# Expert-tile order split into three parts, with earlier loads and stores for the last two batches' results

A Trainium2 kernel in raw Bass, reviewed for correctness before it was run.

## The reference

~~~python
import numpy as np
import jax
import jax.numpy as jnp
def _softmax(x, axis=-1):
    return jax.nn.softmax(x, axis=axis)
def _gelu(x):
    return jax.nn.gelu(x, approximate=True)
def _silu(x):
    return jax.nn.silu(x)
def _sigmoid(x):
    return jax.nn.sigmoid(x)
def _layernorm(x, axis=-1, eps=1e-05):
    m = jnp.mean(x, axis=axis, keepdims=True)
    v = jnp.var(x, axis=axis, keepdims=True)
    return (x - m) / jnp.sqrt(v + eps)
def _scatter_add(tgt, idx, src, axis=0):
    return tgt.at[idx].add(src)
def _segment_sum(src, seg, n):
    return jax.ops.segment_sum(src, seg, n)
kernel_name = 'mk_seq_postln_d1_jaxref_r8_d602ba'
def setup_inputs(seed: int=0):
    np.random.seed(seed)
    _w = jnp.asarray
    def _L0_attn_setup():
        import jax, jax.numpy as jnp
        import numpy as np
        DIM = 128
        N_HEADS = 16
        B, T = (2, 256)
        key = jax.random.key(seed)
        ks = jax.random.split(key, 9)
        s = 1.0 / np.sqrt(DIM)
        return {'x': jax.random.normal(ks[0], (B, T, DIM), dtype=jnp.float32), 'Wq': jax.random.normal(ks[1], (DIM, DIM), dtype=jnp.float32) * s, 'bq': jnp.zeros((DIM,), dtype=jnp.float32), 'Wk': jax.random.normal(ks[2], (DIM, DIM), dtype=jnp.float32) * s, 'bk': jnp.zeros((DIM,), dtype=jnp.float32), 'Wv': jax.random.normal(ks[3], (DIM, DIM), dtype=jnp.float32) * s, 'bv': jnp.zeros((DIM,), dtype=jnp.float32), 'Wo': jax.random.normal(ks[4], (DIM, DIM), dtype=jnp.float32) * s, 'bo': jnp.zeros((DIM,), dtype=jnp.float32)}
    _L0_attn_in = _L0_attn_setup()
    def _L0_ffn_setup():
        import jax, jax.numpy as jnp
        import numpy as np
        B, S, D, E, F = (2, 128, 128, 14, 256)
        key = jax.random.key(seed)
        k0, k1, k2, k3 = jax.random.split(key, 4)
        h = jax.random.normal(k0, (B, S, D), jnp.float32)
        gate_w = jax.random.normal(k1, (E, D), jnp.float32) * 0.02
        w1 = jax.random.normal(k2, (E, D, F), jnp.float32) * (1.0 / np.sqrt(D).astype(np.float32))
        b1 = jnp.zeros((E, F), jnp.float32)
        w2 = jax.random.normal(k3, (E, F, D), jnp.float32) * (1.0 / np.sqrt(F).astype(np.float32))
        b2 = jnp.zeros((E, D), jnp.float32)
        return {'h': h, 'gate_w': gate_w, 'w1': w1, 'b1': b1, 'w2': w2, 'b2': b2}
    _L0_ffn_in = _L0_ffn_setup()
    _d = {'L0_attn_x': _L0_attn_in['x'], 'L0_attn_Wq': _L0_attn_in['Wq'], 'L0_attn_bq': _L0_attn_in['bq'], 'L0_attn_Wk': _L0_attn_in['Wk'], 'L0_attn_bk': _L0_attn_in['bk'], 'L0_attn_Wv': _L0_attn_in['Wv'], 'L0_attn_bv': _L0_attn_in['bv'], 'L0_attn_Wo': _L0_attn_in['Wo'], 'L0_attn_bo': _L0_attn_in['bo'], 'L0_ffn_gate_w': _L0_ffn_in['gate_w'], 'L0_ffn_w1': _L0_ffn_in['w1'], 'L0_ffn_b1': _L0_ffn_in['b1'], 'L0_ffn_w2': _L0_ffn_in['w2'], 'L0_ffn_b2': _L0_ffn_in['b2']}
    _x0 = _d['L0_attn_x']
    _d['L0_attn_x'] = jax.random.normal(jax.random.fold_in(jax.random.key(seed), 1), (8, 512, 128), dtype=_x0.dtype)
    del _x0
    return _d
def reference(L0_attn_x, L0_attn_Wq, L0_attn_bq, L0_attn_Wk, L0_attn_bk, L0_attn_Wv, L0_attn_bv, L0_attn_Wo, L0_attn_bo, L0_ffn_gate_w, L0_ffn_w1, L0_ffn_b1, L0_ffn_w2, L0_ffn_b2):
    def _L0_attn_ref(x, Wq, bq, Wk, bk, Wv, bv, Wo, bo):
        import jax, jax.numpy as jnp
        import numpy as np
        DIM = 128
        N_HEADS = 16
        B, T = (2, 256)
        Bv, Tv, d = x.shape
        n = N_HEADS
        hd = d // n
        Q = x @ Wq.T + bq
        K = x @ Wk.T + bk
        V = x @ Wv.T + bv
        Q = Q.reshape(Bv, Tv, n, hd).transpose(0, 2, 1, 3)
        K = K.reshape(Bv, Tv, n, hd).transpose(0, 2, 1, 3)
        V = V.reshape(Bv, Tv, n, hd).transpose(0, 2, 1, 3)
        scale = 1.0 / jnp.sqrt(jnp.asarray(d, dtype=x.dtype))
        scores = jnp.einsum('bnqd,bnkd->bnqk', Q, K) * scale
        causal = jnp.tril(jnp.ones((Tv, Tv), dtype=bool))
        scores = jnp.where(causal, scores, jnp.asarray(-jnp.inf, dtype=scores.dtype))
        attn = jax.nn.softmax(scores, axis=-1)
        out = jnp.einsum('bnqk,bnkd->bnqd', attn, V)
        out = out.transpose(0, 2, 1, 3).reshape(Bv, Tv, d)
        return out @ Wo.T + bo
    def _L0_ffn_ref(h, gate_w, w1, b1, w2, b2):
        import jax, jax.numpy as jnp
        import numpy as np
        B, S, D, E, F = (2, 128, 128, 14, 256)
        Bb, Ss, Dd = h.shape
        x = h.reshape(Bb * Ss, Dd)
        logits = x @ gate_w.T
        probs = jax.nn.softmax(logits, axis=-1)
        top2_p, top2_i = jax.lax.top_k(probs, 2)
        w = top2_p / jnp.maximum(top2_p.sum(-1, keepdims=True), 1e-10)
        hh = jnp.einsum('nd,edf->nef', x, w1) + b1
        hh = jax.nn.gelu(hh, approximate=False)
        all_out = jnp.einsum('nef,efd->ned', hh, w2) + b2
        n = jnp.arange(x.shape[0])
        out0 = all_out[n, top2_i[:, 0]]
        out1 = all_out[n, top2_i[:, 1]]
        moe_out = w[:, 0:1] * out0 + w[:, 1:2] * out1
        result = jnp.clip(x + moe_out, -100.0, 100.0).reshape(Bb, Ss, Dd)
        return result
    x = L0_attn_x
    x = _layernorm(x + _L0_attn_ref(x, L0_attn_Wq, L0_attn_bq, L0_attn_Wk, L0_attn_bk, L0_attn_Wv, L0_attn_bv, L0_attn_Wo, L0_attn_bo), axis=-1)
    x = _layernorm(x + _L0_ffn_ref(x, L0_ffn_gate_w, L0_ffn_w1, L0_ffn_b1, L0_ffn_w2, L0_ffn_b2), axis=-1)
    return x
_drawn_inputs = setup_inputs
def setup_inputs(seed=0):
    import zlib
    import numpy as np
    out = dict(_drawn_inputs(seed))
    spreads = {'L0_attn_bq': (0.0, 0.63),
     'L0_attn_bk': (0.0, 0.8),
     'L0_attn_bv': (0.0, 0.1),
     'L0_attn_bo': (0.0, 0.1),
     'L0_ffn_b1': (0.0, 0.348),
     'L0_ffn_b2': (0.0, 0.1)}
    factors = {}
    for name, (base, spread) in spreads.items():
        noise = np.random.default_rng([zlib.crc32(name.encode()), seed]).standard_normal(out[name].shape)
        drawn = base * np.exp(spread * noise) if base else spread * noise
        out[name] = jnp.asarray(drawn.astype(out[name].dtype))
    for name, factor in factors.items():
        out[name] = (out[name] * factor).astype(out[name].dtype)
    return out
~~~

## The kernel before

This version passed the check below.

Parts that the change does not touch are left out, as marked.

~~~python
from contextlib import ExitStack
import concourse.bass as bass
from concourse import mybir
ALU = mybir.AluOpType
ACT = mybir.ActivationFunctionType
AX = mybir.AxisListType
F32 = mybir.dt.float32
F32R = mybir.dt.float32r
BF16 = mybir.dt.bfloat16
I32 = mybir.dt.int32
def post_ln_attention_moe(nc, x, xT, WqT, bq, WkT, bk, WvT, bv, WoT, bo, gateT, w1, b1T, w2, b2, out):
    B, T, D = x.shape
    P = 128
    H = 16
    HD = D // H
    NQ = T // P
    NG = H // 4
    E, _, F = w1.shape
    FC = F // P
    NTOK = B * T
    TILES = NTOK // P
    TOPK = 2
    REG = NTOK + P
    ROW = D + 4
    DUMP = E * REG
    STEP = 16
    HLAG, YLAG = 2, 4
    RING = 4
    LOOK = 4
    WR = 8
    ADD_LAG = 4
    B1_AT, W2_AT, B2_AT, WCOLS = F, F + FC, 2 * F + FC, 2 * F + FC + D
    FIN = 4
    LEFT, LINKS = 2, 6
    NT = NTOK * TOPK // P + E - 1
    KNOWN = B - 2
    FULL = 32
    PARTS = 2 * E
    SETTLED = (KNOWN * T * TOPK + E * (P - 1)) // P
    assert FULL <= (KNOWN * T * TOPK - E * (P - 1)) // P
    SCALE = 1.0 / float(D) ** 0.5
    EPS = 1e-5
    NEG = -1e30
    NBANK = 10
    NUNIT = 5
    EB = NQ * E
    with ExitStack() as ctx:
        def sb(name, shape, dt=F32):
            return ctx.enter_context(nc.sbuf_tensor(name, shape, dt))
        def sem(name):
            return ctx.enter_context(nc.semaphore(name))
        dq = nc.dram_tensor("dq", [H, HD, 8, T], BF16).ap()
        dk = nc.dram_tensor("dk", [2, H, HD, 8, T], BF16).ap()
        xs_dram = nc.dram_tensor("xs_dram", [DUMP + P, ROW], F32).ap()
        o_dram = nc.dram_tensor("o_dram", [TOPK * NTOK, D], F32).ap()
# ... lines 56 to 62 left out
        DG = D + E
# ... lines 64 to 72 left out
        PER = NQ * TOPK * D
# ... lines 74 to 85 left out
        TB = T // 32
# ... lines 87 to 141 left out
        PICK = 8
        PICKS = ((0, 1, 2), (0, 2), (0, 4), (0,))
        PICK_OF = {("q", 1): (0, 0), ("q", 2): (1, 3), ("q", 3): (3, 4), ("k", 1): (0, 2), ("k", 2): (2, 1), ("k", 3): (3, 0)}
# ... lines 145 to 165 left out
        psum = ctx.enter_context(nc.psum_tensor("psum", [P, 8, T], F32))
# ... lines 167 to 170 left out
        S = {n: sem(n) for n in """
# ... lines 172 to 186 left out
        ITEMS = ("ot", "q", "k", "va", "vb", "on", "woa", "wob", "rk")
# ... lines 188 to 195 left out
        MISC = {
# ... lines 197 to 199 left out
        PART_STEP = 2
        UNIT_AT = {1: 0, 3: 1, 5: 2, 7: 3, 9: 4}
        STRIP = 32
        TWO = 2 * STRIP
        UNIT_PARTS = ([(7, 0)], [(6, 0), (0, 7 * TWO)], [(5, 0), (1, 6 * TWO)], [(4, 0), (2, 5 * TWO)], [(3, 0)])
        PV_AT = {4: (0,), 8: (1, 3, 2)}
        PV_LAST = {6: (0,), 9: (1, 3, 2)}
        PV_MASKS = {0: 4, 1: 4, 3: 5, 2: 6}
        PV_EXPS = {0: 7, 1: 9, 3: 9, 2: 10}
        OT_AT = (0, 8, -1)
        OT_LAST = (1, 0, -2)
        FOLD_AT = {0: 0, 3: 1, 6: 2}
        SHARED_AT = {(1, 4): "woa", (1, 6): "wob", (3, 9): "rk"}
        STATS_AT = {(1, 5): (0, 1), (1, 7): (2, 3)}
        AGGR_AT = (1, 8)
        LOGITS_AT = (2, 2)
        LN_AT = {(2, 6): (0, 1), (2, 8): (2, 3)}
        TOP_AT = {(2, 4): (0,), (2, 6): (1,), (2, 8): (2,), (3, 1): (3,), (3, 2): (4,), (3, 4): (5,), (3, 6): (6,)}
        RANK_AT = {(0, 1): (0,), (0, 3): (1,), (0, 5): (2,)}
        NTOP = 11
        LAST = {
# ... lines 221 to 228 left out
        TABLE_AT = ((2, 6), (3, 0), (3, 7), (3, 8))
        BIAS_AT = (0, 3)
        IDS_AT = (0, 4)
        OFFSET_AT = (2, 1)
        SCATTER_AT = {(0, 1): (0, 1), (1, 0): (2,), (1, 1): (3,), (2, 0): (4, 5), (2, 1): (6, 7)}
# ... lines 234 to 249 left out
        ORDER = sorted(MISC)
# ... lines 251 to 265 left out
        def lookup(engine, row, top, j):
            at = j if j < FULL else j - FULL
            _, found = nc.values_load_multi_w_load_instructions(
                tile_ei[j >= FULL][row:row + 1, at:at + LOOK], engines=(engine,), min_val=0, max_val=top,
                skip_runtime_bounds_check_because="the table's entries are clamped as they are made")
            return found
# ... lines 272 to 278 left out
        def lags(engine, j):
            return (1, 2) if j < TAIL_STEPS[engine] else (HLAG, YLAG)
        def late(engine, j, n):
            first = j - lags(engine, j)[n]
            return first if j < TAIL_STEPS[engine] or first >= TAIL_STEPS[engine] - (1, 2)[n] else -1
        TAIL = {
            "pe": {(0, 5): (0, 1), (0, 7): (2,), (0, 9): (3,), (1, 0): (4, 5), (1, 4): (6,),
                   (1, 6): (7, 8, 9, 10, 11)},
            "act": {(0, 5): (0, 1, 2, 3), (1, 0): (4, 5), (1, 4): (6, 7, 8), (2, 4): (9, 10), (3, 2): (11,)},
            "dve": {(0, 9): (4,), (1, 1): (5, 6), (1, 5): (7,), (1, 9): (8,), (2, 5): (9,), (2, 9): (10,),
                    (3, 3): (11,), (3, 7): (12,)}}
        DVE_AHEAD = 4
        SPREADS = ((0, 1), (2, 3), (4, 5))
        TAIL_STEPS = {"pe": 12, "act": 12, "dve": 13}
        TABLE_STEP = 13
        TAKE_STEP = 16
        OUT_AHEAD = 4
        OUT_FIRST = 9
        FIRST_STEPS = 17
        TAB_STEPS = 13
        DIAG_FROM = 14
        def tile_live(j, count=NT):
            return 0 <= j < count
        def seg(g, j):
            h = g % 2
            at = {0: h * T, 1: 2 * T + h * T, 3: 2 * T + h * T + 3 * P, 2: 4 * T + h * 2 * P}[j]
            return at, T - P * j
        def pad_rows(eng, engine, first, end):
            eng.wait_ge(S["free_known"], 1)
# ... lines 308 to 314 left out
        def _(sp):
# ... lines 316 to 384 left out
            def load_tiles(first, end):
                for j in range(first, end):
                    if (j - first) % LOOK == 0:
                        found = lookup(mybir.EngineType.SP, 1, DUMP, j)
                    if j >= STEP:
                        sp.wait_ge(y_scattered[j % STEP], 16 * (j // STEP))
                    sp.dma_start(xs[:, j % STEP, :], xs_dram[bass.ds(found[(j - first) % LOOK], P), :]
                                 ).then_inc(xs_loaded[j % STEP], 16)
            def body(b, odd):
                for c in range(NG):
# ... lines 395 to 427 left out
                    if c == 0 and b == B:
                        sp.wait_ge(S["tables_ready"], 1)
                        for parity in range(2):
                            sp.wait_ge(scattered[parity], KNOWN // 2 * NQ * TOPK * 16)
                        load_tiles(0, STEP)
                    if c == 2 and live(b - 1):
# ... lines 434 to 439 left out
            batches(body)
            load_tiles(STEP, STEP + OUT_FIRST)
            pad_rows(sp, mybir.EngineType.SP, 0, E // 2)
            pad_rows(sp, mybir.EngineType.SP, E // 2, E)
            sp.dma_start(xs_dram[DUMP:DUMP + P, :], pad[:]).then_inc(S["padded"], 16)
            load_tiles(STEP + OUT_FIRST, FULL)
            sp.wait_ge(S["padded"], 16 * (E + 1))
            for parity in range(2):
                sp.wait_ge(scattered[parity], B // 2 * NQ * TOPK * 16)
            sp.wait_ge(S["tables_ready"], 2)
            load_tiles(FULL, NT)
            def load_results(q):
                sp.dma_start(fin_o(q).rearrange("p i k d -> p (i k) d"),
                             o_dram[q * T * TOPK:(q + 1) * T * TOPK, :].rearrange("(p r) d -> p r d", p=P)
                             ).then_inc(o_loaded[q], 16)
            def store_results(q, rows):
                sp.dma_start(out[q].rearrange("(i p) d -> p i d", p=P)[:, rows[0]:rows[-1] + 1, :],
                             xr[:, q * T:(q + 1) * T].rearrange("p (i d) -> p i d", i=NQ)[:, rows[0]:rows[-1] + 1, :]
                             ).then_inc(out_stored, 16)
            for n in range(STEP):
                sp.wait_ge(y_scattered[n], 16 * -(-(SETTLED - n) // STEP))
            sp.wait_ge(S["pv_filled"], NG * B)
            for q in range(KNOWN):
                if q >= 2:
                    sp.wait_ge(o_loaded[q - 2], 16)
                load_results(q)
            for n in range(STEP):
                sp.wait_ge(y_scattered[n], 16 * -(-(NT - n) // STEP))
            for q in range(KNOWN, B):
                load_results(q)
            for q in range(B - LEFT):
                sp.wait_ge(S["fin_ready"], NQ * (q + 1))
                store_results(q, range(NQ))
            for half in range(2):
                sp.wait_ge(S["fin_last"], LINKS + 2 * half + 2)
                store_results(B - 1, (2 * half, 2 * half + 1))
                sp.wait_ge(S["fin_ready"], NQ * (B - 2) + 2 * half + 2)
                store_results(B - 2, (2 * half, 2 * half + 1))
            sp.wait_ge(out_stored, 16 * (B + 2))
        @block.gpsimd
        def _(pool):
            pool.memset(ident[:], 0.0).then_inc(S["idents_ready"], 1)
            pool.memset(nident[:], 0.0).then_inc(S["masks_ready"], 1)
            pool.memset(picks, 0.0).then_inc(S["picks_ready"], 1)
            pool.memset(k_ones[:], 0.0).then_inc(S["picks_ready"], 1)
            pool.wait_ge(S["masks_ready"], 1)
            pool.affine_select(out=nident[:], in_=nident[:], compare_op=ALU.not_equal, fill=-1.0, base=0,
                               pattern=[[-1, P]], channel_multiplier=1).then_inc(S["masks_ready"], 1)
            done_picks = 2
            for n, rows in enumerate(PICKS):
# ... lines 490 to 527 left out
            def reciprocal_spread(b):
                pool.wait_ge(S["aggr_ready"], NQ * (b + 1))
                pool.tensor_scalar(vpe[:], mv[:, :, 1], EPS, None, ALU.add).then_inc(S["vpe_ready"], 1)
                pool.tensor_scalar(moff[:], mv[:, :, 0], -1.0, None, ALU.mult).then_inc(S["moff_link"], 1)
                pool.wait_ge(S["vpe_ready"], b + 1)
                pool.tensor_tensor(rstd[:], vpe[:], mhalf[:], ALU.pow).then_inc(S["rstd_ready"], 1)
# ... lines 534 to 536 left out
            def body(b, odd):
                for c in range(NG):
                    if live(b):
                        n = (b * NG + c) * NBANK
                        for p in range(2):
# ... lines 542 to 544 left out
                            for upto, view in () if last_group(b, c) else (
                                    (4, pr[:, 0:4 * T].rearrange("p (n t) -> p n t", t=T)[:, :, 0:P]),
                                    (4, pr[:, 2 * T:4 * T].rearrange("p (n t) -> p n t", t=T)[:, :, 3 * P:4 * P]),
                                    (5, pr[:, 4 * T:5 * T].rearrange("p (n t) -> p n t", t=2 * P)[:, :, 0:P])):
                                pool.wait_ge(S["exp_done"], n + 5 * p + upto)
                                pool.affine_select(out=view, in_=view, compare_op=ALU.is_ge, fill=0.0, base=0,
                                                   pattern=[[0, view.shape[1]], [1, P]], channel_multiplier=-1
# ... lines 552 to 570 left out
            def add_bias(b):
                pool.wait_ge(S["x_loaded"], 16 * (b + 1))
                if not (b == 0):
                    pool.wait_ge(drained["wob"], b)
                else:
                    pool.wait_ge(S["bo_folded"], 1)
                pool.wait_ge(drained["vb"], b + 1)
                pool.tensor_tensor(xbo[:], xb[:], bo_bc[:].unsqueeze(1).to_broadcast([P, NQ, DG]),
                                   ALU.add).then_inc(S["xbo_ready"], 1)
            def place_ids(b, odd):
# ... lines 581 to 587 left out
                pool.wait_ge(S["x1_ids"], TOPK * (b + 1))
                pool.tensor_scalar(slot[:], slot[:], float(T * TOPK), None, ALU.add).then_inc(S["slot_ready"], 1)
            def send_rows(b, c, p, odd):
                at = LAST["scatter"] if closing(b) else SCATTER_AT
# ... lines 592 to 603 left out
            def put_out(first, end):
                for j in range(first, end):
                    u = j % STEP
                    pool.wait_ge(S["y_copied"], j + 1)
                    pool.indirect_dma_start(
                        o_dram, bass.IndirectOffsetOnAxis(xs[:, u, D:D + 1].bitcast(I32), 0), y_sb[:, u, :], None,
                        bounds_check=TOPK * NTOK - 1, oob_is_err=False).then_inc(y_scattered[u], 16)
            batches(body)
            put_out(OUT_FIRST, NT)
            def spread(n):
# ... lines 614 to 616 left out
                rs, off, mv_of = (t[:, at:at + count] for t in (fin_rs, fin_off, fin_mv))
                pool.tensor_scalar(rs, mv_of[:, :, :, 1], EPS, None, ALU.add).then_inc(S["fin_terms"], 1)
                pool.tensor_scalar(off, mv_of[:, :, :, 0], -1.0, None, ALU.mult).then_inc(S["fin_terms"], 1)
                pool.wait_ge(S["fin_terms"], 3 * n + 2)
                pool.tensor_tensor(rs, rs, mhalf[:].unsqueeze(1).to_broadcast([P, count, NQ]), ALU.pow
# ... lines 622 to 627 left out
        def _(act):
# ... lines 629 to 649 left out
            def keep_values(b, item):
# ... lines 651 to 659 left out
                act.activation(xb[:, first:first + 2, D:DG], halves[:, :, D:DG], ACT.Copy
                               ).then_inc(drained[item], 1)
            def layernorm_rows(b, rows, odd):
                if not (b < 2):
# ... lines 664 to 730 left out
            def diagonal(n):
                q, k, i = n // (TOPK * NQ), n // NQ % TOPK, n % NQ
                act.activation(diag[:, q, k, i, :], ident[:], ACT.Copy,
                               scale=gw[:, 4 + k, q * NQ + i:q * NQ + i + 1]).then_inc(S["diag_ready"], 1)
            for j in range(TAIL_STEPS["act"], NT + HLAG):
                step(j)
                if j == DIAG_FROM:
# ... lines 738 to 740 left out
            act.activation(fin_root[:, LEFT, 0:1], k_ones[:], ACT.Sqrt)
            def scale_rows(q, rows):
                for n in rows:
                    at = xr[:, q * T + P * n:q * T + P * n + P]
                    act.activation(at, at, ACT.Identity, bias=fin_off[:, q, n:n + 1], scale=fin_rs[:, q, n:n + 1]
                                   ).then_inc(S["fin_ready"], 1)
            for q in range(B - LEFT):
                act.wait_ge(S["fin_off"], 1 + [q in these for these in SPREADS].index(True))
                scale_rows(q, range(NQ))
                if q == B - LEFT - 1:
                    act.wait_ge(S["fin_last"], 1)
                    act.activation(fin_root[:, 0:LEFT], fin_var[:], ACT.Sqrt).then_inc(S["fin_rooted"], 1)
            act.wait_ge(S["fin_last"], LINKS)
            scale_rows(B - 2, range(NQ))
        @block.tensor
        def _(pe):
            def columns(out, stationary, moving, **flags):
                for g in range(4):
                    last = pe.matmul(out[32 * g:32 * g + 32], stationary[:, 32 * g:32 * g + 32], moving,
                                     skip_group_check=True, **flags)
                return last
            def whole_or_columns(b, out, stationary, moving, start):
                if b == 0:
                    return pe.matmul(out, stationary, moving, start=start, stop=True, skip_group_check=True)
                return columns(out, stationary, moving, start=start, stop=True)
            def score_unit(b, c, u):
# ... lines 767 to 799 left out
            def score_bank(b, c, k):
# ... lines 801 to 816 left out
                last.then_inc(S["st_filled"], 1)
            def pv(b, c, tiles):
                n = b * NG + c
                if last_group(b, c):
                    pe.wait_ge(S["exp_done"], NBANK * n + max(PV_EXPS[j] for j in tiles))
                else:
                    pe.wait_ge(S["masked"], 6 * n + max(PV_MASKS[j] for j in tiles))
                if 0 in tiles:
                    pe.wait_ge(drained["vb"], b + 1)
                    if c % 2 == 0 and n >= 2:
                        pe.wait_ge(drained["ot"], n // 2)
                for j in tiles:
                    for g in range(4):
# ... lines 830 to 850 left out
            def shared(b, c, k, item, odd):
# ... lines 852 to 857 left out
                elif prev is not None:
                    pe.wait_ge(drained[prev[0]], prev[1])
                if item in ("q", "k"):
                    if item == "k" and b == 0:
# ... lines 862 to 872 left out
                if item in ("woa", "wob"):
                    if closing(ob) and item == "woa":
                        pe.wait_ge(S["tables_ready"], 1)
                    pe.wait_ge(drained["on"], ob + 1)
                    for n in range(2):
                        i = n if item == "woa" else n + 2
# ... lines 879 to 924 left out
            def turn_table(n):
                if n == 0:
                    pe.wait_ge(drained["rk"], B - 1)
                    pe.wait_ge(S["first_link"], FIRST_STEPS)
                else:
                    pe.wait_ge(drained["rk"], B)
                    pe.wait_ge(S["tab_link"], TAB_STEPS)
                pe.transpose(ps_m[0:2, 0:P], tile_tab[:], ident[:]).then_inc(S["tab_T"], 1)
# ... lines 933 to 936 left out
            def fold(part):
                if part == 0:
                    pe.wait_ge(drained["vb"], 1)
                    pe.wait_ge(S["wo_loaded"], 16 * 9)
                    pe.transpose(ps_m[:, 0:P], wo_sb[:, 0:D], ident[:])
# ... lines 942 to 954 left out
            def step(j):
                first, second = late("pe", j, 0), late("pe", j, 1)
                if tile_live(j):
                    r = j % STEP
                    pe.wait_ge(xs_loaded[r], 16 * (j // STEP + 1))
                    if j >= 2:
                        pe.wait_ge(S["xsT_copied"], j - 1)
# ... lines 962 to 965 left out
                if tile_live(first):
                    pe.wait_ge(S["xsT_copied"], first + 1)
                    pe.wait_ge(S["w_copied"], first + 1)
                    if first >= 2:
                        pe.wait_ge(S["gelu_done"], first - 1)
# ... lines 971 to 974 left out
                if tile_live(second):
# ... lines 976 to 980 left out
                    elif second == FULL + 2:
                        pe.wait_ge(drained["ot"], NG * B // 2)
                    elif second == FULL + 3:
                        pe.wait_ge(S["tables_ready"], 2)
# ... lines 985 to 1019 left out
            batches(body)
            for j in range(TAIL_STEPS["pe"], NT + YLAG):
                if j == TABLE_STEP:
                    turn_table(1)
                step(j)
            def residual(q):
                for n in range(NQ):
                    pe.matmul(psum[:, q, P * n:P * n + P], ident[:], xr[:, q * T + P * n:q * T + P * n + P],
                              start=(n == 0), stop=False, skip_group_check=True)
            def weighted(q):
                pe.wait_ge(S["diag_ready"], (q + 1) * TOPK * NQ)
                pe.wait_ge(o_loaded[q], 16)
                for n in range(NQ):
                    for k in range(TOPK):
                        last = pe.matmul(psum[:, q, P * n:P * n + P], diag[:, q, k, n, :], fin_o(q)[:, n, k, :],
                                         start=False, stop=(k == TOPK - 1), skip_group_check=True)
                last.then_inc(S["summed"], 1)
            pe.wait_ge(S["xr_copied"], 16 * B)
            pe.wait_ge(S["xsT_copied"], NT)
            pe.wait_ge(S["gelu_done"], NT)
            for q in range(KNOWN):
                if q == 4:
                    pe.wait_ge(S["y_copied"], NT)
                residual(q)
                weighted(q)
            for q in range(KNOWN, B):
                residual(q)
            for q in range(KNOWN, B):
                weighted(q)
        @block.vector
        def _(dve):
            def linker(s, base):
                n = [0]
                def link(ins):
                    n[0] += 1
                    ins.then_inc(s, 1)
                    dve.wait_ge(s, base + n[0])
                return link
            marks, turned = ov[:, 0, :], onT_sb[:, 0:32]
            dve.memset(marks, 0.0).then_inc(S["scratch_src"], 1)
# ... lines 1060 to 1064 left out
            dve.wait_ge(S["scratch_src"], 3)
            dve.tensor_copy(filler[:, 1, :], turned[:, 0:1].to_broadcast([P, 2 * T])).then_inc(S["scratch_src"], 1)
            dve.memset(mean_w[:], 1.0 / D).then_inc(S["const_ready"], 1)
            for h in range(2):
                dve.memset(kst[64 * h:64 * h + 64, :, 1 - h, :, :], 0.0).then_inc(S["st_zeroed"], 1)
            dve.memset(ones[:], 1.0).then_inc(S["const_ready"], 1)
            dve.memset(vst[:, :, :, 0:16], 0.0)
            dve.memset(vst[:, :, :, 16 + HD + 1:48], 0.0).then_inc(S["const_ready"], 1)
            dve.memset(vst[:, :, :, 16 + HD:16 + HD + 1], 1.0).then_inc(S["const_ready"], 1)
            for buffers in x1s:
                for buffer in buffers:
                    dve.memset(buffer[:, :, D:ROW], 0.0)
            dve.memset(jumps[:, 0, 0:E - 1], 1.0)
            dve.memset(jumps[:, 0, E - 1:E], 1.0 - E)
            dve.memset(jumps[:, 0, E:PARTS], 1.0)
            dve.memset(begins[:, PARTS:PARTS + 1], 0.0)
            dve.wait_ge(S["bias_means"], 1)
            dve.tensor_tensor(wv_sb[:, D:DG], gate_sb[:], psum[:, 3, 0:E], ALU.subtract).then_inc(S["gate_centred"], 1)
            dve.wait_ge(S["picks_ready"], 2 + sum(len(rows) for rows in PICKS) + 4)
            dve.wait_ge(S["picked"], 1)
            dve.tensor_scalar(kst[64:P, 0, 1, 0, :], psum[64:P, 5, :], k_ones[64:P, 0:1], None, ALU.add
                              ).then_inc(S["stacked_dve"], 1)
            dve.wait_ge(S["picked"], 3)
            dve.tensor_copy(qst[:, 0, 0, :], psum[:, 2, :]).then_inc(S["stacked_dve"], 1)
            dve.wait_ge(S["picked"], 2)
            dve.tensor_scalar(kst[64:P, 0, 1, 1, :], psum[64:P, 6, :], k_ones[64:P, 0:1], None, ALU.add
                              ).then_inc(S["stacked_dve"], 1)
            def fold(part):
# ... lines 1093 to 1114 left out
            def normalise(b, c):
                pairs = (b * NG + c) // 2
                dve.wait_ge(S["pv_filled"], b * NG + c + 1)
                if not (pairs < 1):
                    dve.wait_ge(S["o_ready"], pairs)
                dve.transpose(ov[:].rearrange("p n w -> p (n w)"), ps_o).then_inc(drained["ot"], 1)
                dve.wait_ge(drained["ot"], pairs + 1)
                halves = ov[:].rearrange("p n (two w) -> p n two w", two=2)
                dve.reciprocal(rz[:].unsqueeze(3), halves[:, :, :, HD:HD + 1]).then_inc(S["rz_ready"], 1)
# ... lines 1124 to 1128 left out
                if c == NG - 1:
                    if not (b == 0):
                        dve.wait_ge(filled["wob"], b)
                    dve.wait_ge(S["o_ready"], pairs + 1)
                    dve.transpose(onT_sb[:], o_sb[:].rearrange("p n w -> p (n w)")).then_inc(drained["on"], 1)
            def split_maxima(b, c):
                n = b * NG + c
                dve.wait_ge(S["s_reduced"], NUNIT * (n + 1))
                halves = nmax[:, c, :].bitcast(BF16)
                low, high = (halves.rearrange("p (s two) -> p two s", two=2)[:, part_of, :] for part_of in range(2))
                dve.tensor_tensor(low, nmax[:, c, :], high, ALU.subtract).then_inc(S["m_split"], 1)
                dve.wait_ge(S["m_split"], n + 1)
                if not (n < 2):
# ... lines 1142 to 1150 left out
            def last_variance():
                dve.wait_ge(S["aggr_ready"], NQ * B)
                dve.tensor_scalar(vpe[:], mv[:, :, 1], EPS, None, ALU.add).then_inc(S["vpe_ready"], 1)
            def last_offset():
                dve.wait_ge(S["rstd_ready"], B)
                dve.scalar_tensor_tensor(out=moff[:], in0=mv[:, :, 0], scalar=-1.0, in1=rstd[:], op0=ALU.mult,
                                         op1=ALU.mult).then_inc(S["moff_ready"], 1)
            def last_bias():
                dve.wait_ge(S["x_loaded"], 16 * B)
                dve.wait_ge(drained["wob"], B - 1)
                dve.wait_ge(drained["vb"], B)
                dve.tensor_tensor(xbo[:], xb[:], bo_bc[:].unsqueeze(1).to_broadcast([P, NQ, DG]),
                                  ALU.add).then_inc(S["xbo_ready"], 1)
            def statistics(b, rows):
                dve.wait_ge(drained["woa" if rows[0] == 0 else "wob"], b + 1)
                for i in rows:
                    dve.bn_stats(st[:, i, :], y[:, i, 0:D]).then_inc(S["stats_ready"], 1)
# ... lines 1168 to 1171 left out
            def shared(b, c, item, odd):
# ... lines 1173 to 1176 left out
                if item in ("woa", "wob"):
# ... lines 1178 to 1182 left out
                    dve.tensor_tensor(y[:, first:first + 2, :], halves, xbo[:, first:first + 2, :], ALU.add
                                      ).then_inc(done, 1)
                if item == "rk":
                    dve.wait_ge(filled["rk"], ob + 1)
                    dve.wait_ge(S["top_link"], NTOP * (ob + 1))
                    dve.tensor_tensor(rank[:], ps_m[:, 0:EB].rearrange("p (i e) -> p i e", i=NQ),
                                      nxt[:].unsqueeze(1).to_broadcast([P, NQ, E]), ALU.add
                                      ).then_inc(S["rank_link"], 1)
                    dve.wait_ge(S["rank_link"], 3 * ob + 1)
                    dve.tensor_tensor(nxt[:], nxt[:], ps_m[:, EB:EB + E], ALU.add).then_inc(done, 1)
            def logits(b):
                dve.wait_ge(drained["wob"], b + 1)
                dve.wait_ge(S["rstd_ready"], b + 1)
                dve.tensor_tensor(lg_of(b), y[:, :, D:DG], bc(rstd[:]), ALU.mult).then_inc(S["lg_link"], 1)
# ... lines 1197 to 1204 left out
            def top_part(b, part):
# ... lines 1206 to 1228 left out
                    top_wait(b, 10)
                    dve.tensor_tensor(hot[:, 1], rev[:], bc(top_i[:, 1, :]), ALU.is_equal).then_inc(link, 1)
                    top_wait(b, 11)
                    dve.tensor_tensor(hotb[:], hot[:, 0], hot[:, 1], ALU.add).then_inc(S["hot_ready"], 1)
                if part == 6 and b == B - 1:
                    top_wait(b, 11)
                    every = lgm[:].rearrange("p (t e) -> p t e", e=E)
                    dve.tensor_tensor(every, every, top_v[:, 0, :].unsqueeze(2).to_broadcast([P, TILES, E]),
                                      ALU.subtract).then_inc(link, 1)
                    dve.tensor_tensor(dm[:], top_v[:, 1, :], top_v[:, 0, :], ALU.subtract).then_inc(link, 1)
            def counts():
                return dve.tensor_tensor(tabs[:, 0, :], nxt[:], reg0[:], ALU.subtract)
            def tiles(table, last_part):
                rows_of, tiles_of = tabs[:, 0, :], tabs[:, 1, :]
                table(dve.tensor_scalar(rows_of, rows_of, 1.0 / P, last_part - 0.5 + 1.0 / 512, ALU.mult, ALU.add))
                table(dve.tensor_copy(tabs_i[:], rows_of))
                table(dve.tensor_copy(tiles_of, tabs_i[:]))
            def entries(table):
                passed, moved, upto, step_to = (tabs[:, n, :] for n in range(4))
                table(dve.tensor_scalar(passed, upto, tile_no[:, 0:1], None, ALU.is_le))
                table(dve.tensor_tensor(moved, passed, step_to, ALU.mult))
                table(dve.tensor_reduce(tile_tab[:], tabs[:, 0:2, :], AX.X, ALU.add))
            def clamps(table):
                table(dve.tensor_scalar(tile_tab[:, 0:1], tile_tab[:, 0:1], float(E - 1), float(WCOLS), ALU.min,
                                        ALU.mult))
                table(dve.tensor_scalar(tile_tab[:, 1:2], tile_tab[:, 1:2], float(DUMP), None, ALU.min))
            def first_table(part):
                tiles_of, upto, step_to = (tabs[:, n, :] for n in range(1, 4))
                if part == 0:
                    dve.wait_ge(S["iota_ready"], 8)
                    dve.wait_ge(drained["rk"], KNOWN)
                    dve.memset(unit[:], 1.0).then_inc(S["first_link"], 1)
                    counts().then_inc(S["first_link"], 1)
                elif part == 1:
                    dve.wait_ge(S["first_link"], 2)
                    table = linker(S["first_link"], 2)
                    tiles(table, 0.0)
                    table(dve.tensor_scalar(begins[:, E:PARTS], tabs[:, 0, :], (P - 1.0) / P, None, ALU.add))
                    table(dve.tensor_tensor_scan(upto, unit[:, 0:E], tiles_of, 0.0, ALU.mult, ALU.add))
                    table(dve.tensor_scalar(step_to, tiles_of, -float(P), float(REG), ALU.mult, ALU.add))
                    table(dve.tensor_tensor(region[:, 0:E], upto, tiles_of, ALU.subtract))
                    table(dve.tensor_scalar(region[:, 0:E], region[:, 0:E], -1.0, float(FULL), ALU.mult, ALU.add))
                    table(dve.scalar_tensor_tensor(out=done, in0=region[:, 0:E], scalar=0.0, in1=tiles_of,
                                                   op0=ALU.max, op1=ALU.min))
                    entries(table)
                    table(dve.scalar_tensor_tensor(out=tile_tab[:, 1:2], in0=tile_no[:], scalar=float(P),
                                                   in1=tile_tab[:, 1:2], op0=ALU.mult, op1=ALU.add))
                    clamps(table)
                else:
                    table = linker(S["first_link"], FIRST_STEPS)
                    settled = begins[:, E:PARTS]
                    table(dve.tensor_copy(tabs_i[:], settled))
                    table(dve.tensor_copy(settled, tabs_i[:]))
                    table(dve.tensor_tensor(to_do[:, 0:E], settled, done, ALU.subtract))
                    table(dve.tensor_tensor(region[:], begins[:, 1:PARTS + 1], begins[:, 0:PARTS], ALU.subtract))
                    table(dve.tensor_scalar(region[:], region[:], float(P), None, ALU.mult))
                    table(dve.scalar_tensor_tensor(out=region[:], in0=jumps[:, 0, :], scalar=float(REG), in1=region[:],
                                                   op0=ALU.mult, op1=ALU.add))
                    table(dve.tensor_tensor(rest[:], tile_no[:], done[:, 0:1], ALU.add))
            def second_table():
                dve.wait_ge(drained["rk"], B)
                dve.tensor_copy(first_free[:], nxt[0:1, :]).then_inc(S["free_known"], 1)
                table = linker(S["tab_link"], 0)
                table(counts())
                tiles(table, (P - 1.0) / P)
                table(dve.tensor_tensor(to_do[:, E:PARTS], tabs[:, 1, :], begins[:, E:PARTS], ALU.subtract))
                table(dve.tensor_tensor_scan(upto2[:], unit[:], to_do[:], 0.0, ALU.mult, ALU.add))
                table(dve.scalar_tensor_tensor(out=jumps[:, 1, :], in0=to_do[:], scalar=-float(P), in1=region[:],
                                               op0=ALU.mult, op1=ALU.add))
                table(dve.tensor_scalar(passed2[:], upto2[:], tile_no[:, 0:1], None, ALU.is_le))
                table(dve.tensor_tensor(jumped[:], jumps[:], passed2[:].unsqueeze(1).to_broadcast([P, 2, PARTS]),
                                        ALU.mult))
                table(dve.tensor_reduce(tile_tab[:], jumped[:], AX.X, ALU.add))
                table(dve.scalar_tensor_tensor(out=tile_tab[:, 1:2], in0=rest[:], scalar=float(P),
                                               in1=tile_tab[:, 1:2], op0=ALU.mult, op1=ALU.add))
                clamps(table)
            def take_table(n):
                dve.wait_ge(S["tab_T"], n + 1)
# ... lines 1307 to 1309 left out
            def step(j):
# ... lines 1311 to 1320 left out
                if tile_live(j):
# ... lines 1322 to 1327 left out
                    dve.tensor_copy(expert(j),
                                    experts[:].rearrange("p e f -> p (e f)")[:, bass.ds(found[j // LOOK][j % LOOK], WCOLS)]
                                    ).then_inc(S["w_copied"], 1)
            def gates():
                dve.wait_ge(S["gate_exp"], 2)
# ... lines 1333 to 1342 left out
            def rank_part(b, part, odd):
                link = S["rank_link"]
                if part == 0:
                    dve.wait_ge(drained["rk"], b + 1)
                    dve.tensor_tensor(placed[:], hot[:], rank[:].unsqueeze(1).to_broadcast([P, TOPK, NQ, E]), ALU.mult
                                      ).then_inc(link, 1)
# ... lines 1349 to 1423 left out
            for q in range(B + 1):
# ... lines 1425 to 1429 left out
                if g >= 0:
# ... lines 1431 to 1433 left out
                    for n in range(NQ):
                        dve.bn_stats(fin_st[:, g % 2, n, :], xr[:, g * T + P * n:g * T + P * n + P]).then_inc(S["fin_moments"], 1)
                    for n in range(NQ):
                        dve.wait_ge(S["fin_moments"], 2 * NQ * g + n + 1)
# ... lines 1438 to 1457 left out
_NAMES = ['x', 'xT', 'WqT', 'bq', 'WkT', 'bk', 'WvT', 'bv', 'WoT', 'bo', 'gateT', 'w1', 'b1T', 'w2', 'b2']
def kernel(**inputs):
# ... lines 1460 to 1476 left out
    for name in _NAMES:
        v = _np.ascontiguousarray(laid[name])
        arrays[f"in_{name}"] = v
        args.append(nc.dram_tensor(f"in_{name}", v.shape, _mybir.dt.from_np(v.dtype), kind="ExternalInput").ap())
    out = nc.dram_tensor("out", laid['x'].shape, F32, kind="ExternalOutput").ap()
# ... lines 1482 to 1485 left out
~~~

## The change

The change sorts the MoE tiles after the first 32 into three groups: tiles holding rows of the first six batches, tiles first reached by batch 6, and the rest. Batch 6's expert results can then be loaded once 69 tiles have landed, instead of waiting for all 77. The PE combines batches 6 and 7 in plain order, the Pool's last pair of normalisation spreads is split so that batch 4 need not wait for batch 5, and the ScalarE queue stores batch 6 itself.

~~~diff
--- before.py
+++ after.py
@@ -34,10 +34,10 @@
     LEFT, LINKS = 2, 6
     NT = NTOK * TOPK // P + E - 1
     KNOWN = B - 2
     FULL = 32
-    PARTS = 2 * E
-    SETTLED = (KNOWN * T * TOPK + E * (P - 1)) // P
+    PARTS = 3 * E
+    SETTLED = {upto: (upto * T * TOPK + E * (P - 1)) // P for upto in (KNOWN, B - 1)}
     assert FULL <= (KNOWN * T * TOPK - E * (P - 1)) // P
     SCALE = 1.0 / float(D) ** 0.5
     EPS = 1e-5
     NEG = -1e30
@@ -287,9 +287,9 @@
             "act": {(0, 5): (0, 1, 2, 3), (1, 0): (4, 5), (1, 4): (6, 7, 8), (2, 4): (9, 10), (3, 2): (11,)},
             "dve": {(0, 9): (4,), (1, 1): (5, 6), (1, 5): (7,), (1, 9): (8,), (2, 5): (9,), (2, 9): (10,),
                     (3, 3): (11,), (3, 7): (12,)}}
         DVE_AHEAD = 4
-        SPREADS = ((0, 1), (2, 3), (4, 5))
+        SPREADS = ((0, 1), (2, 3), (4,), (5,))
         TAIL_STEPS = {"pe": 12, "act": 12, "dve": 13}
         TABLE_STEP = 13
         TAKE_STEP = 16
         OUT_AHEAD = 4
@@ -455,27 +455,28 @@
             def store_results(q, rows):
                 sp.dma_start(out[q].rearrange("(i p) d -> p i d", p=P)[:, rows[0]:rows[-1] + 1, :],
                              xr[:, q * T:(q + 1) * T].rearrange("p (i d) -> p i d", i=NQ)[:, rows[0]:rows[-1] + 1, :]
                              ).then_inc(out_stored, 16)
-            for n in range(STEP):
-                sp.wait_ge(y_scattered[n], 16 * -(-(SETTLED - n) // STEP))
+            def landed(tiles):
+                for n in range(STEP):
+                    sp.wait_ge(y_scattered[n], 16 * -(-(tiles - n) // STEP))
+            landed(SETTLED[KNOWN])
             sp.wait_ge(S["pv_filled"], NG * B)
             for q in range(KNOWN):
                 if q >= 2:
                     sp.wait_ge(o_loaded[q - 2], 16)
                 load_results(q)
-            for n in range(STEP):
-                sp.wait_ge(y_scattered[n], 16 * -(-(NT - n) // STEP))
-            for q in range(KNOWN, B):
-                load_results(q)
+            landed(SETTLED[B - 1])
+            sp.wait_ge(S["w_copied"], NT)
+            load_results(B - 2)
+            landed(NT)
+            load_results(B - 1)
             for q in range(B - LEFT):
                 sp.wait_ge(S["fin_ready"], NQ * (q + 1))
                 store_results(q, range(NQ))
             for half in range(2):
                 sp.wait_ge(S["fin_last"], LINKS + 2 * half + 2)
                 store_results(B - 1, (2 * half, 2 * half + 1))
-                sp.wait_ge(S["fin_ready"], NQ * (B - 2) + 2 * half + 2)
-                store_results(B - 2, (2 * half, 2 * half + 1))
             sp.wait_ge(out_stored, 16 * (B + 2))
         @block.gpsimd
         def _(pool):
             pool.memset(ident[:], 0.0).then_inc(S["idents_ready"], 1)
@@ -750,9 +751,16 @@
                 if q == B - LEFT - 1:
                     act.wait_ge(S["fin_last"], 1)
                     act.activation(fin_root[:, 0:LEFT], fin_var[:], ACT.Sqrt).then_inc(S["fin_rooted"], 1)
             act.wait_ge(S["fin_last"], LINKS)
-            scale_rows(B - 2, range(NQ))
+            q = B - 2
+            for half in range(2):
+                scale_rows(q, (2 * half, 2 * half + 1))
+            for half in range(2):
+                act.wait_ge(S["fin_ready"], NQ * q + 2 * half + 2)
+                act.dma_start(out[q].rearrange("(i p) d -> p i d", p=P)[:, 2 * half:2 * half + 2, :],
+                              xr[:, q * T:(q + 1) * T].rearrange("p (i d) -> p i d", i=NQ)[:, 2 * half:2 * half + 2, :]
+                              ).then_inc(out_stored, 16)
         @block.tensor
         def _(pe):
             def columns(out, stationary, moving, **flags):
                 for g in range(4):
@@ -1036,16 +1044,12 @@
                 last.then_inc(S["summed"], 1)
             pe.wait_ge(S["xr_copied"], 16 * B)
             pe.wait_ge(S["xsT_copied"], NT)
             pe.wait_ge(S["gelu_done"], NT)
-            for q in range(KNOWN):
+            for q in range(B):
                 if q == 4:
                     pe.wait_ge(S["y_copied"], NT)
                 residual(q)
-                weighted(q)
-            for q in range(KNOWN, B):
-                residual(q)
-            for q in range(KNOWN, B):
                 weighted(q)
         @block.vector
         def _(dve):
             def linker(s, base):
@@ -1073,11 +1077,11 @@
             dve.memset(vst[:, :, :, 16 + HD:16 + HD + 1], 1.0).then_inc(S["const_ready"], 1)
             for buffers in x1s:
                 for buffer in buffers:
                     dve.memset(buffer[:, :, D:ROW], 0.0)
-            dve.memset(jumps[:, 0, 0:E - 1], 1.0)
-            dve.memset(jumps[:, 0, E - 1:E], 1.0 - E)
-            dve.memset(jumps[:, 0, E:PARTS], 1.0)
+            for at in range(0, PARTS, E):
+                dve.memset(jumps[:, 0, at:at + E - 1], 1.0)
+                dve.memset(jumps[:, 0, at + E - 1:at + E], 1.0 - E)
             dve.memset(begins[:, PARTS:PARTS + 1], 0.0)
             dve.wait_ge(S["bias_means"], 1)
             dve.tensor_tensor(wv_sb[:, D:DG], gate_sb[:], psum[:, 3, 0:E], ALU.subtract).then_inc(S["gate_centred"], 1)
             dve.wait_ge(S["picks_ready"], 2 + sum(len(rows) for rows in PICKS) + 4)
@@ -1237,10 +1241,10 @@
                                       ALU.subtract).then_inc(link, 1)
                     dve.tensor_tensor(dm[:], top_v[:, 1, :], top_v[:, 0, :], ALU.subtract).then_inc(link, 1)
             def counts():
                 return dve.tensor_tensor(tabs[:, 0, :], nxt[:], reg0[:], ALU.subtract)
-            def tiles(table, last_part):
-                rows_of, tiles_of = tabs[:, 0, :], tabs[:, 1, :]
+            def tiles(table, last_part, tiles_of):
+                rows_of = tabs[:, 0, :]
                 table(dve.tensor_scalar(rows_of, rows_of, 1.0 / P, last_part - 0.5 + 1.0 / 512, ALU.mult, ALU.add))
                 table(dve.tensor_copy(tabs_i[:], rows_of))
                 table(dve.tensor_copy(tiles_of, tabs_i[:]))
             def entries(table):
@@ -1261,10 +1265,10 @@
                     counts().then_inc(S["first_link"], 1)
                 elif part == 1:
                     dve.wait_ge(S["first_link"], 2)
                     table = linker(S["first_link"], 2)
-                    tiles(table, 0.0)
-                    table(dve.tensor_scalar(begins[:, E:PARTS], tabs[:, 0, :], (P - 1.0) / P, None, ALU.add))
+                    tiles(table, 0.0, tiles_of)
+                    table(dve.tensor_scalar(begins[:, E:2 * E], tabs[:, 0, :], (P - 1.0) / P, None, ALU.add))
                     table(dve.tensor_tensor_scan(upto, unit[:, 0:E], tiles_of, 0.0, ALU.mult, ALU.add))
                     table(dve.tensor_scalar(step_to, tiles_of, -float(P), float(REG), ALU.mult, ALU.add))
                     table(dve.tensor_tensor(region[:, 0:E], upto, tiles_of, ALU.subtract))
                     table(dve.tensor_scalar(region[:, 0:E], region[:, 0:E], -1.0, float(FULL), ALU.mult, ALU.add))
@@ -1275,12 +1279,15 @@
                                                    in1=tile_tab[:, 1:2], op0=ALU.mult, op1=ALU.add))
                     clamps(table)
                 else:
                     table = linker(S["first_link"], FIRST_STEPS)
-                    settled = begins[:, E:PARTS]
+                    settled = begins[:, E:2 * E]
                     table(dve.tensor_copy(tabs_i[:], settled))
                     table(dve.tensor_copy(settled, tabs_i[:]))
-                    table(dve.tensor_tensor(to_do[:, 0:E], settled, done, ALU.subtract))
+                    dve.wait_ge(drained["rk"], B - 1)
+                    table(counts())
+                    tiles(table, (P - 1.0) / P, begins[:, 2 * E:PARTS])
+                    table(dve.tensor_tensor(to_do[:, 0:2 * E], begins[:, E:PARTS], begins[:, 0:2 * E], ALU.subtract))
                     table(dve.tensor_tensor(region[:], begins[:, 1:PARTS + 1], begins[:, 0:PARTS], ALU.subtract))
                     table(dve.tensor_scalar(region[:], region[:], float(P), None, ALU.mult))
                     table(dve.scalar_tensor_tensor(out=region[:], in0=jumps[:, 0, :], scalar=float(REG), in1=region[:],
                                                    op0=ALU.mult, op1=ALU.add))
@@ -1289,10 +1296,10 @@
                 dve.wait_ge(drained["rk"], B)
                 dve.tensor_copy(first_free[:], nxt[0:1, :]).then_inc(S["free_known"], 1)
                 table = linker(S["tab_link"], 0)
                 table(counts())
-                tiles(table, (P - 1.0) / P)
-                table(dve.tensor_tensor(to_do[:, E:PARTS], tabs[:, 1, :], begins[:, E:PARTS], ALU.subtract))
+                tiles(table, (P - 1.0) / P, tabs[:, 1, :])
+                table(dve.tensor_tensor(to_do[:, 2 * E:PARTS], tabs[:, 1, :], begins[:, 2 * E:PARTS], ALU.subtract))
                 table(dve.tensor_tensor_scan(upto2[:], unit[:], to_do[:], 0.0, ALU.mult, ALU.add))
                 table(dve.scalar_tensor_tensor(out=jumps[:, 1, :], in0=to_do[:], scalar=-float(P), in1=region[:],
                                                op0=ALU.mult, op1=ALU.add))
                 table(dve.tensor_scalar(passed2[:], upto2[:], tile_no[:, 0:1], None, ALU.is_le))
~~~

## The check

The check is the build for the chip, then a run in the instruction-level simulator with its race detector on. The run must end, and the outputs must be finite and agree with the reference within bounds. The ways it can end:

A. it passes
B. a data race: two accesses to the same memory (SBUF, PSUM or DRAM) that nothing orders, a PSUM bank conflict among them
C. a semaphore race: a wait that different increments can meet, or an increment or clear that is not ordered with a wait and can change what the wait sees
D. deadlock or hang: instructions wait on each other for ever, whether the build finds the cycle, the simulator stops, or the run times out
E. NaN or inf turns up in an output or on the way
F. wrong values: finite, but they differ from the reference by more than the check allows
G. a read of memory that was never written or still holds another tile's data, or an access out of bounds
H. the build refuses the kernel: no space, an operand or instruction that the hardware rules do not allow, or a check of the builder such as low-precision accumulation
I. the chip stops the program with an error

## The review, before the run

Constants: E=14, P=128, B=8, so NT=77, FULL=32, PARTS=42. `SETTLED` is 61 for six batches and 69 for seven. Both are sound upper bounds on the sum of ceilings.

**Semaphore counts**
- `first_link`: part 0 adds 2 and part 1 adds 15, so `FIRST_STEPS = 17` still holds. Part 2 counts from 17 through its own linker.
- `tab_link`: 1+3+1+1+1+1+1+1+1+2 = 13 = `TAB_STEPS`.
- `out_stored`: six whole stores, two halves of batch 7 from SP and two halves of batch 6 from ACT make ten, matching `16 * (B + 2)`.
- `fin_ready`: ACT makes 24 increments for q<6. It then waits for 26 and 28, which its own `scale_rows(q, ...)` calls supply earlier in program order.
- `SPREADS` now has four entries, and ACT's `index(True)` gives 3 and 4 for q=4 and q=5. The Pool's loop over spreads is not shown and is assumed to follow the tuple.
- PE finale: bank q is used only for batch q, and `y_copied` ≥ NT still precedes bank 4. `summed` keeps its order.

**Table arithmetic**
- `begins` holds done, settled after six and settled after seven, with a trailing 0.
- `to_do[:, 0:2 * E]` and the second table's `2 * E:PARTS` slice are the right differences. They sum to total−32.
- The rounding to a ceiling is unchanged.

**Least trusted: the last jump**
- The old code set `jumps[:, 0, E:PARTS]` to 1.0 throughout. A tile past the end therefore summed to expert E and a row ≥ DUMP. `clamps` turned that into expert E−1 and the DUMP rows, whose ids are out of bounds and are dropped.
- The new loop also writes `1.0 - E` at index 41, the end of the last part. Once every part is passed, the jumps sum to 0.
- The row becomes P·(tile_no + done[0]) + P·(0 − done[0]) − P·Σto_do = P·(tile_no − Σto_do). That is row 0, 128, 256 and so on of expert 0. `min(DUMP)` does not catch it.
- NT is a worst case. With roughly half a tile of padding per expert, about 71 tiles are real, so about six trailing tiles replay expert 0.

Replayed tiles carry real ids, and `put_out` scatters them into `o_dram` again. Their early rows belong to batches 0, 1 and 2.

SP issues `load_results(q)` for those batches after `landed(SETTLED[KNOWN])`, which covers only 61 tiles. Nothing orders the scatters of tiles 71 to 76 against those reads. The Pool waits only on `y_copied`. The Trainium skill's DMA page says that only a completion semaphore orders two DMAs.

The rewritten bits should be identical, so the values would survive. It is still an unordered read and write of the same DRAM rows. The old version overlapped scatters with these loads legally, because their addresses were disjoint.

The replayed scatter is ordered after the original one through the ring wait on `y_scattered` where the original lies at least `STEP` slots back, so there the write-after-write is safe.

**Second effect**
- With six replays, rows up to 768 of expert 0 are loaded. Only its count (about 585) plus 128 pad rows are written. The tail may therefore be NaN-filled `xs_dram`.

**Other doubts**
- Part 2 reads `nxt` after `drained["rk"]` ≥ 7. It must run between the seventh and eighth rank updates. The call site under `TABLE_AT` is not shown. Too early would hang the DVE. Too late would make the third part empty and the 69-tile bound wrong.
- `load_results(B - 2)` now runs while tiles are in flight, guarded by `w_copied` ≥ NT. That fits a buffer laid over the expert weights, but the alias is not shown.
- Buffers sized by PARTS grow by a few hundred bytes per partition, which is unlikely to exhaust space.

Chances: A 0.14, B 0.47, C 0.02, D 0.09, E 0.13, F 0.05, G 0.07, H 0.02, I 0.01.

Forecast: B

## The result

The version produced NaN or inf.

~~~text
NonfiniteError: xs_dram has 1848 nan elements, 10.9375%
~~~

## The repair

A later version passed the same check. Against the failing version:

~~~diff
--- before.py
+++ after.py
@@ -1074,19 +1074,19 @@
             dve.memset(ones[:], 1.0).then_inc(S["const_ready"], 1)
             dve.memset(vst[:, :, :, 0:16], 0.0)
             dve.memset(vst[:, :, :, 16 + HD + 1:48], 0.0).then_inc(S["const_ready"], 1)
             dve.memset(vst[:, :, :, 16 + HD:16 + HD + 1], 1.0).then_inc(S["const_ready"], 1)
             for buffers in x1s:
                 for buffer in buffers:
                     dve.memset(buffer[:, :, D:ROW], 0.0)
             for at in range(0, PARTS, E):
                 dve.memset(jumps[:, 0, at:at + E - 1], 1.0)
-                dve.memset(jumps[:, 0, at + E - 1:at + E], 1.0 - E)
+                dve.memset(jumps[:, 0, at + E - 1:at + E], 1.0 - E if at + E < PARTS else 1.0)
             dve.memset(begins[:, PARTS:PARTS + 1], 0.0)
             dve.wait_ge(S["bias_means"], 1)
             dve.tensor_tensor(wv_sb[:, D:DG], gate_sb[:], psum[:, 3, 0:E], ALU.subtract).then_inc(S["gate_centred"], 1)
             dve.wait_ge(S["picks_ready"], 2 + sum(len(rows) for rows in PICKS) + 4)
             dve.wait_ge(S["picked"], 1)
             dve.tensor_scalar(kst[64:P, 0, 1, 0, :], psum[64:P, 5, :], k_ones[64:P, 0:1], None, ALU.add
                               ).then_inc(S["stacked_dve"], 1)
             dve.wait_ge(S["picked"], 3)
             dve.tensor_copy(qst[:, 0, 0, :], psum[:, 2, :]).then_inc(S["stacked_dve"], 1)
~~~

## Why

The fault is the last entry of the expert-step row in the changed setup loop:

`dve.memset(jumps[:, 0, at + E - 1:at + E], 1.0 - E)`

With `PARTS = 3 * E` = 42, the loop writes `1.0 - E` at indices 13, 27 and 41. The entries at 13 and 27 are right, because passing expert 13 in one part leads back to expert 0 of the next part. After index 41 there is no next part. The version before had 1.0 in its own last entry, index 27, through `dve.memset(jumps[:, 0, E:PARTS], 1.0)`.

**What a trailing tile gets.** There are `NT` = 77 tile slots, a worst case, so the slots past the last real tile have passed all 42 entries.
- Expert: each part sums to 13·1 + (1 − 14) = 0, so the expert is 0 instead of 14. In the version before, 14 was cut to 13 by `float(E - 1)`.
- Row: `region` sums to P·(0 − done[0]) + REG·0, the `to_do` terms add −P·Σto_do, and `rest` adds P·(tile_no + done[0]). The result is P·(tile_no − Σto_do).

The trailing tiles therefore point at rows 0, 128, 256 and so on of expert 0. The cut at `float(DUMP)` works only on rows at or above DUMP, so it does nothing here.

**How the message arises.** SP loads each slot as 128 rows of `ROW` = 132 elements, 16896 in all. The message's 1848 elements are 10.9375% of 16896, and 1848 = 14·132. One tile load thus met exactly 14 rows of `xs_dram` that were never written.

This fits a replayed tile that runs past expert 0's rows and its pad rows, taken here as 128 from `REG = NTOK + P`, since the body of `pad_rows` is not printed. If the written rows end 114 rows into the tile at row 128k, expert 0 has 128k − 14 rows, for example 498 or 626. That tile holds 114 pad rows and 14 unwritten ones. The simulator fills unwritten memory with NaN.

**Why this came first.** In SP's code `load_tiles(FULL, NT)` stands before `landed(SETTLED[KNOWN])` and before every `load_results`. The tile loads are issued before any read of `o_dram`, so in issue order an overlap between the replayed scatters and those reads comes later.

**The repair.** It writes `1.0 - E if at + E < PARTS else 1.0`. For `at` = 0 and 14 the value is unchanged; for `at` = 28, 42 < 42 is false and the entry is 1.0. The expert sum becomes 14. The row gains 14·REG = DUMP, so it is at or above DUMP and is cut to DUMP.

Those rows are written by `sp.dma_start(xs_dram[DUMP:DUMP + P, :], pad[:])`, and `sp.wait_ge(S["padded"], 16 * (E + 1))` comes before the loads. This cures the address rather than hiding the NaN, and it also ends the replays of real rows.

Nothing else in the repair differs. The third part, `SETTLED`, the split `SPREADS`, the earlier load of batch `B - 2` and the stores from ScalarE all stayed and passed.

**Not settled.** The message does not give expert 0's row count or the slot number. Whether the race detector would have reported the replayed scatters was not run.

## On a chip

Yes, by the code: a trailing tile would take rows of `xs_dram` that this run never wrote, and whatever stands in their id column steers `put_out`, where a stale id within bounds could scatter a wrong row into `o_dram`. The replayed tiles would also rewrite rows of `o_dram` with no completion wait against the `load_results` of the first six batches, and the Trainium skill's DMA page gives only that wait as an ordering. Neither was run on a chip.

## The review in hindsight

The review named the cause: the `1.0 - E` at index 41, the zero sum, the row P·(tile_no − Σto_do), and the failure of `min(DUMP)` to catch it. It also saw the actual outcome, "The tail may therefore be NaN-filled `xs_dram`", but filed it under "Second effect" with 0.13 and forecast B.

The step that went wrong was not asking which effect comes first. Both effects belong to the same trailing tiles, but SP's program issues `load_tiles(FULL, NT)` before `landed(SETTLED[KNOWN])` and `load_results`. The read of unwritten rows is therefore issued before any read of `o_dram` that a replayed scatter could race with.

The review's own figures pointed the same way. About 585 rows plus 128 pad rows end near 713, while six replays reach row 768, so "may" could have been "is likely".

Its doubts about part 2's call site and the `w_copied` guard showed no fault in the passing run of the repaired version, which kept both; the lines that would settle them are not printed.

## What to carry to other kernels

When a table of steps is extended by repeating a block, check the last block apart from the others: its final entry may be the exit for surplus slots and not a wrap to the next block. Sum the whole row for a slot that has passed everything, and see that it still reaches the clamp and the dump area. When one wrong address has several consequences, put them in the issuing engine's program order before choosing which is seen first. A count of bad elements that is a whole multiple of the row length suggests how many rows were unwritten, and the count divided by the reported fraction gives the size of the access.
